# A change to a kernel

A Trainium2 kernel in raw Bass. Each change is traced through the code before it is run; then its result is given, and at the end why.

## The reference

~~~python
import numpy as np
import jax
import jax.numpy as jnp
def _softmax(x, axis=-1):
    return jax.nn.softmax(x, axis=axis)
def _gelu(x):
    return jax.nn.gelu(x, approximate=True)
def _silu(x):
    return jax.nn.silu(x)
def _sigmoid(x):
    return jax.nn.sigmoid(x)
def _layernorm(x, axis=-1, eps=1e-05):
    m = jnp.mean(x, axis=axis, keepdims=True)
    v = jnp.var(x, axis=axis, keepdims=True)
    return (x - m) / jnp.sqrt(v + eps)
def _scatter_add(tgt, idx, src, axis=0):
    return tgt.at[idx].add(src)
def _segment_sum(src, seg, n):
    return jax.ops.segment_sum(src, seg, n)
kernel_name = 'mk_rec_standalone_d1_rec_r8_078547'
def setup_inputs(seed: int=0):
    np.random.seed(seed)
    _w = jnp.asarray
    def _rec_inputs():
        import jax
        import jax.numpy as jnp
        _rk = jax.random.key(seed)
        r_inputs = -4.11716e-05 + 1 * jax.random.normal(jax.random.fold_in(_rk, 1), (2048, 64, 256), jnp.float32)
        return r_inputs
    r_inputs = _rec_inputs()
    def _L0_rec_setup():
        import jax, jax.numpy as jnp
        import numpy as np
        B, N, D = (1024, 64, 256)
        key = jax.random.key(seed)
        inputs = jax.random.normal(key, (B, N, D), dtype=jnp.float32)
        return {'inputs': inputs}
    _L0_rec_all = _L0_rec_setup()
    _L0_rec_in = {k: v for k, v in _L0_rec_all.items() if k in ()}
    del _L0_rec_all
    return {'r_inputs': r_inputs}
def reference(r_inputs):
    import jax
    import jax.numpy as jnp
    def _L0_rec_ref(inputs):
        import jax, jax.numpy as jnp
        import numpy as np
        B, N, D = (1024, 64, 256)
        Z = jnp.einsum('bnd,bmd->bnm', inputs, inputs)
        n = inputs.shape[1]
        li, lj = jnp.tril_indices(n, k=-1)
        return Z[:, li, lj]
    y = _L0_rec_ref(r_inputs)
    return y
_drawn_inputs = setup_inputs
def setup_inputs(seed=0):
    import zlib
    import numpy as np
    out = dict(_drawn_inputs(seed))
    spreads = {}
    factors = {}
    for name, (base, spread) in spreads.items():
        noise = np.random.default_rng([zlib.crc32(name.encode()), seed]).standard_normal(out[name].shape)
        drawn = base * np.exp(spread * noise) if base else spread * noise
        out[name] = jnp.asarray(drawn.astype(out[name].dtype))
    for name, factor in factors.items():
        out[name] = (out[name] * factor).astype(out[name].dtype)
    return out
~~~

## The kernel

This version passes the check below.

~~~python
from contextlib import ExitStack
import concourse.bass as bass
from concourse import mybir
F32 = mybir.dt.float32
NOT_EQUAL = mybir.AluOpType.not_equal
PARTS = 128
HALF = PARTS // 2
BLOCK = 32
QUADRANTS = PARTS // BLOCK
SIDES = 2
def first_column(i):
    return i * (i - 1) // 2
def gram_lower_triangle(nc: bass.Bass, x: bass.AP, y: bass.AP):
    BATCHES, ROWS, DIM = x.shape
    PACKED = y.shape[1]
    JOINED = ROWS // BLOCK
    CHUNKS = DIM // BLOCK
    SLOTS = 2
    TILE = QUADRANTS * SIDES * SLOTS
    PER_SIDE = QUADRANTS * SLOTS
    GROUP = SIDES * PARTS
    TILES = GROUP // TILE
    GROUPS = BATCHES // GROUP
    IN_RING = 8
    TURNED_RING = 2
    SETS = 2
    BANKS = 4
    BANK_ROWS = 4
    PART_ROWS = BANKS * BANK_ROWS
    PARTS_OF_TRIANGLE = ROWS // PART_ROWS
    ARRAY_TILES = QUADRANTS * SIDES
    AHEAD = TURNED_RING
    GIVEN_BY_TILES = TILES // SETS
    GIVEN_A_GROUP = GIVEN_BY_TILES + 2 * (PARTS_OF_TRIANGLE // SETS)
    x_pairs = x.rearrange("b (i r) d -> (b i) (r d)", r=JOINED)
    with ExitStack() as stack:
        def sbuf(name, shape):
            return stack.enter_context(nc.sbuf_tensor(name, shape, F32))
        def semaphore(name):
            return stack.enter_context(nc.semaphore(name))
        x_in = sbuf("x_in", [PARTS, IN_RING, SIDES * SLOTS, JOINED * DIM])
        x_turned = sbuf("x_turned", [PARTS, TURNED_RING, SIDES * SLOTS, CHUNKS, ROWS])
        products = sbuf("products", [PARTS, ROWS, PARTS])
        packed_rows = sbuf("packed_rows", [PARTS, SIDES, PACKED])
        identity = sbuf("identity", [PARTS, PARTS])
        bank_sets = [stack.enter_context(nc.psum_tensor(f"bank_set{s}", [PARTS, BANKS, 2 * BANK_ROWS, ROWS], F32))
                     for s in range(SETS)]
        loaded = [semaphore(f"loaded{k}") for k in range(IN_RING)]
        turned = semaphore("turned")
        multiplied = semaphore("multiplied")
        given_back = [semaphore(f"set_given_back{s}") for s in range(SETS)]
        unpaired = semaphore("unpaired")
        stored = semaphore("stored")
        zeroed = semaphore("zeroed")
        identity_ready = semaphore("identity_ready")
        block = stack.enter_context(nc.Block())
        def rows_of(part, packer):
            first = part * PART_ROWS + packer * (PART_ROWS // 2)
            return range(max(1, first), first + PART_ROWS // 2)
        def pack(engine, copy, packer, group, part):
            engine.wait_ge(unpaired, group * PARTS_OF_TRIANGLE + (part + 1))
            for i in rows_of(part, packer):
                at = i % PART_ROWS
                row = bank_sets[part % SETS][:, at // BANK_ROWS].rearrange("p (r s) j -> p r s j", s=SIDES)
                last = copy(packed_rows[:, :, first_column(i):first_column(i) + i],
                            row[:, at % BANK_ROWS, :, 0:i])
            last.then_inc(given_back[part % SETS], 1)
        @block.sync
        def _(sync):
            with sync.Fori(0, BATCHES // (TILE * IN_RING)) as lap:
                for k in range(IN_RING):
                    sync.wait_ge(turned, lap * IN_RING + (k + 1))
                    first = (lap * IN_RING + k) * (TILE * BLOCK)
                    sync.dma_start(x_in[:, k], x_pairs[bass.ds(first, TILE * BLOCK)].rearrange(
                        "(k p) e -> p k e", p=PARTS)).then_inc(loaded[k], 16)
        @block.gpsimd
        def _(pool):
            pool.sem_inc(turned, IN_RING)
            pool.sem_inc(multiplied, TURNED_RING * ARRAY_TILES)
            pool.sem_inc(given_back[0], 1)
            pool.sem_inc(given_back[1], 1)
            pool.sem_inc(stored, 1)
            nc.gpsimd.memset(identity[:], 0.0).then_inc(zeroed, 1)
            pool.wait_ge(zeroed, 1)
            nc.gpsimd.affine_select(
                out=identity[:], in_=identity[:], compare_op=NOT_EQUAL, fill=1.0, base=0, pattern=[[-1, PARTS]],
                channel_multiplier=1).then_inc(identity_ready, 1)
        @block.vector
        def _(dve):
            def turn(group, t):
                k = t % IN_RING
                laps = TILES // IN_RING
                dve.wait_ge(loaded[k], (group * laps + t // IN_RING + 1) * 16)
                dve.wait_ge(multiplied, (group * TILES + (t + 1)) * ARRAY_TILES)
                nc.vector.transpose(
                    x_turned[:, t % TURNED_RING].rearrange("p k c (i r) -> p k r c i", r=JOINED),
                    x_in[:, k].rearrange("p k (r c d) -> p k r c d", r=JOINED, c=CHUNKS)).then_inc(turned, 1)
            def pack_group(group):
                dve.wait_ge(stored, group * (SIDES * 16) + 1)
                for part in range(PARTS_OF_TRIANGLE):
                    pack(dve, nc.vector.tensor_copy, 1, group, part)
            for t in range(AHEAD):
                turn(0, t)
            with dve.Fori(0, GROUPS - 1) as group:
                for t in range(AHEAD, TILES + AHEAD):
                    turn(group, t)
                pack_group(group)
            for t in range(AHEAD, TILES):
                turn(GROUPS - 1, t)
            pack_group(GROUPS - 1)
        @block.tensor
        def _(pe):
            def multiply(group, q, s):
                pe.wait_ge(given_back[s], group * GIVEN_A_GROUP + q + 1)
                pe.wait_ge(turned, group * TILES + q * SETS + (IN_RING + s + 1))
                for slot in range(SLOTS):
                    for c in range(CHUNKS):
                        for g in range(QUADRANTS):
                            for side in range(SIDES):
                                rows = x_turned[g * BLOCK:(g + 1) * BLOCK, s, side * SLOTS + slot, c, :]
                                done = nc.tensor.matmul(
                                    bank_sets[s][side * HALF:(side + 1) * HALF, g, slot, :], rows, rows,
                                    start=c == 0, stop=c == CHUNKS - 1)
                                if slot == SLOTS - 1 and c == CHUNKS - 1:
                                    done.then_inc(multiplied, 1)
            def unpair(group, part):
                s = part % SETS
                if part == 0:
                    for other in range(SETS):
                        pe.wait_ge(given_back[other], group * GIVEN_A_GROUP + (GIVEN_BY_TILES + 1))
                elif part >= SETS:
                    pe.wait_ge(given_back[s], group * GIVEN_A_GROUP + (GIVEN_BY_TILES + 2 * (part // SETS) + 1))
                for i in range(max(1, part * PART_ROWS), (part + 1) * PART_ROWS):
                    at = i % PART_ROWS
                    last = nc.tensor.transpose(
                        bank_sets[s][:, at // BANK_ROWS].rearrange("p (r s) j -> p r (s j)", s=SIDES)[:, at % BANK_ROWS],
                        products[:, i, :], identity[:])
                last.then_inc(unpaired, 1)
            pe.wait_ge(identity_ready, 1)
            with pe.Fori(0, GROUPS) as group:
                with pe.Fori(0, TILES // SETS) as q:
                    for s in range(SETS):
                        multiply(group, q, s)
                for part in range(PARTS_OF_TRIANGLE):
                    unpair(group, part)
        @block.scalar
        def _(act):
            def keep(group, q, s):
                act.wait_ge(multiplied, (group * TILES + q * SETS + (TURNED_RING + s + 1)) * ARRAY_TILES)
                nc.scalar.copy(
                    products[:, :, bass.ds((q * SETS + s) * PER_SIDE, PER_SIDE)].rearrange(
                        "p i (b g) -> p i b g", g=QUADRANTS),
                    bank_sets[s][:, :, 0:SLOTS, :].rearrange("p g b i -> p i b g")).then_inc(given_back[s], 1)
            def store(group):
                for s in range(SETS):
                    act.wait_ge(given_back[s], group * GIVEN_A_GROUP + (GIVEN_A_GROUP + 1))
                rows = y[bass.ds(group * GROUP, GROUP)].rearrange("(t s u) c -> s t u c", s=SIDES, u=PER_SIDE)
                for side in range(SIDES):
                    act.dma_start(rows[side], packed_rows[:, side, :]).then_inc(stored, 16)
            with act.Fori(0, GROUPS) as group:
                with act.Fori(0, TILES // SETS) as q:
                    for s in range(SETS):
                        keep(group, q, s)
                act.wait_ge(stored, group * (SIDES * 16) + 1)
                for part in range(PARTS_OF_TRIANGLE):
                    pack(act, nc.scalar.copy, 0, group, part)
                store(group)
            act.wait_ge(stored, GROUPS * (SIDES * 16) + 1)
def kernel(r_inputs):
    import numpy as np
    from concourse import bacc
    from concourse.bass_utils import run_bass_kernel_spmd
    x = np.ascontiguousarray(r_inputs)
    batches, rows, _ = x.shape
    nc = bacc.Bacc("TRN2", target_bir_lowering=False, num_devices=1)
    x_dram = nc.dram_tensor("x_dram", x.shape, F32, kind="ExternalInput").ap()
    y_dram = nc.dram_tensor("y_dram", (batches, rows * (rows - 1) // 2), F32, kind="ExternalOutput").ap()
    gram_lower_triangle(nc, x_dram, y_dram)
    result = run_bass_kernel_spmd(nc, [{"x_dram": x}], core_ids=[0])
    return result.results[0]["y_dram"]
~~~

## The check

Each version is built for the chip and then run in the instruction-level simulator with its race detector on. The run must end, and the outputs must be finite and agree with the reference within bounds. A version can fail by a data race, a semaphore race, a deadlock, NaN or inf, wrong values, a read of memory that it has not written, or a refusal by the build. The simulator fills memory that was never written with NaN and refuses most reads of bytes that still belong to an earlier tile.

## Change 1, to the kernel above

~~~diff
--- before.py
+++ after.py
@@ -13,159 +13,198 @@
 def gram_lower_triangle(nc: bass.Bass, x: bass.AP, y: bass.AP):
     BATCHES, ROWS, DIM = x.shape
     PACKED = y.shape[1]
-    JOINED = ROWS // BLOCK
+    JOINED = 8
     CHUNKS = DIM // BLOCK
     SLOTS = 2
-    TILE = QUADRANTS * SIDES * SLOTS
-    PER_SIDE = QUADRANTS * SLOTS
+    PER_QUADRANT = SIDES * SLOTS
+    TILE = QUADRANTS * PER_QUADRANT
+    TILES = BATCHES // TILE
+    PER_SIDE = TILE // SIDES
     GROUP = SIDES * PARTS
-    TILES = GROUP // TILE
     GROUPS = BATCHES // GROUP
+    GROUP_TILES = GROUP // TILE
     IN_RING = 8
-    TURNED_RING = 2
     SETS = 2
     BANKS = 4
-    BANK_ROWS = 4
-    PART_ROWS = BANKS * BANK_ROWS
-    PARTS_OF_TRIANGLE = ROWS // PART_ROWS
+    BANK_SLOTS = 8
     ARRAY_TILES = QUADRANTS * SIDES
-    AHEAD = TURNED_RING
-    GIVEN_BY_TILES = TILES // SETS
-    GIVEN_A_GROUP = GIVEN_BY_TILES + 2 * (PARTS_OF_TRIANGLE // SETS)
-    x_pairs = x.rearrange("b (i r) d -> (b i) (r d)", r=JOINED)
+    PAIRS = TILES // SETS
+    GROUP_PAIRS = GROUP_TILES // SETS
+    PAIR_ROWS = ROWS // GROUP_PAIRS
+    BANK_ROWS = PAIR_ROWS // BANKS
+    LAST_PARTS = 4
+    LAST_ROWS = ROWS // LAST_PARTS
+    LAST_BANK_ROWS = LAST_ROWS // BANKS
+    STEP = 2
+    x_rows = x.rearrange("b (i r) d -> (b i) (r d)", r=JOINED)
     with ExitStack() as stack:
         def sbuf(name, shape):
             return stack.enter_context(nc.sbuf_tensor(name, shape, F32))
         def semaphore(name):
             return stack.enter_context(nc.semaphore(name))
-        x_in = sbuf("x_in", [PARTS, IN_RING, SIDES * SLOTS, JOINED * DIM])
-        x_turned = sbuf("x_turned", [PARTS, TURNED_RING, SIDES * SLOTS, CHUNKS, ROWS])
-        products = sbuf("products", [PARTS, ROWS, PARTS])
-        packed_rows = sbuf("packed_rows", [PARTS, SIDES, PACKED])
+        x_in = sbuf("x_in", [PARTS, IN_RING, JOINED * DIM])
+        x_turned = sbuf("x_turned", [PARTS, SETS, CHUNKS, PER_QUADRANT * ROWS])
+        products = sbuf("products", [PARTS, 2 * ROWS, PARTS])
+        packed_rows = sbuf("packed_rows", [PARTS, 2, SIDES, PACKED])
+        staged_rows = sbuf("staged_rows", [PARTS, PAIR_ROWS, PARTS])
         identity = sbuf("identity", [PARTS, PARTS])
-        bank_sets = [stack.enter_context(nc.psum_tensor(f"bank_set{s}", [PARTS, BANKS, 2 * BANK_ROWS, ROWS], F32))
+        bank_sets = [stack.enter_context(nc.psum_tensor(f"bank_set{s}", [PARTS, BANKS, BANK_SLOTS, ROWS], F32))
                      for s in range(SETS)]
         loaded = [semaphore(f"loaded{k}") for k in range(IN_RING)]
-        turned = semaphore("turned")
-        multiplied = semaphore("multiplied")
+        turned = [semaphore(f"turned{s}") for s in range(SETS)]
         given_back = [semaphore(f"set_given_back{s}") for s in range(SETS)]
+        multiplied = [semaphore(f"multiplied{s}") for s in range(SETS)]
         unpaired = semaphore("unpaired")
-        stored = semaphore("stored")
+        last_unpaired = semaphore("last_unpaired")
+        last_packed = [semaphore("last_packed_by_scalar"), semaphore("last_packed_by_vector")]
+        stored = [semaphore(f"stored{b}") for b in range(2)]
         zeroed = semaphore("zeroed")
         identity_ready = semaphore("identity_ready")
         block = stack.enter_context(nc.Block())
-        def rows_of(part, packer):
-            first = part * PART_ROWS + packer * (PART_ROWS // 2)
-            return range(max(1, first), first + PART_ROWS // 2)
-        def pack(engine, copy, packer, group, part):
-            engine.wait_ge(unpaired, group * PARTS_OF_TRIANGLE + (part + 1))
-            for i in rows_of(part, packer):
-                at = i % PART_ROWS
-                row = bank_sets[part % SETS][:, at // BANK_ROWS].rearrange("p (r s) j -> p r s j", s=SIDES)
-                last = copy(packed_rows[:, :, first_column(i):first_column(i) + i],
-                            row[:, at % BANK_ROWS, :, 0:i])
-            last.then_inc(given_back[part % SETS], 1)
+        def pack_row(copy, group, i, bank, slot, s):
+            return copy(packed_rows[:, group % 2, :, first_column(i):first_column(i) + i],
+                        bank_sets[s][:, bank, slot:slot + SIDES, 0:i])
+        def pack_last(engine, copy, packer):
+            group = GROUPS - 1
+            banks = range(packer * (BANKS // 2), (packer + 1) * (BANKS // 2))
+            for part in range(LAST_PARTS):
+                engine.wait_ge(last_unpaired, part + 1)
+                for bank in banks:
+                    for r in range(LAST_BANK_ROWS):
+                        i = part * LAST_ROWS + bank * LAST_BANK_ROWS + r
+                        if i > 0:
+                            last = pack_row(copy, group, i, bank, r * SIDES, part % SETS)
+                last.then_inc(last_packed[packer], 1)
         @block.sync
         def _(sync):
-            with sync.Fori(0, BATCHES // (TILE * IN_RING)) as lap:
-                for k in range(IN_RING):
-                    sync.wait_ge(turned, lap * IN_RING + (k + 1))
-                    first = (lap * IN_RING + k) * (TILE * BLOCK)
-                    sync.dma_start(x_in[:, k], x_pairs[bass.ds(first, TILE * BLOCK)].rearrange(
-                        "(k p) e -> p k e", p=PARTS)).then_inc(loaded[k], 16)
+            for t in range(TILES):
+                k = t % IN_RING
+                if t >= IN_RING:
+                    sync.wait_ge(turned[t % SETS], ((t - IN_RING) // SETS + 2) * STEP)
+                sync.dma_start(x_in[:, k], x_rows[t * PARTS:(t + 1) * PARTS]).then_inc(loaded[k], 16)
+            group = GROUPS - 1
+            rows = y[group * GROUP:(group + 1) * GROUP].rearrange("(q s) c -> q s c", s=SIDES)
+            for part in range(LAST_PARTS):
+                for packer in range(2):
+                    sync.wait_ge(last_packed[packer], part + 1)
+                columns = slice(first_column(max(1, part * LAST_ROWS)), first_column((part + 1) * LAST_ROWS))
+                sync.dma_start(rows[:, :, columns], packed_rows[:, group % 2, :, columns]).then_inc(stored[group % 2], 16)
+            for b in range(2):
+                sync.wait_ge(stored[b], ((GROUPS - 1 - b) // 2 + (1 if b != group % 2 else LAST_PARTS)) * 16)
         @block.gpsimd
         def _(pool):
-            pool.sem_inc(turned, IN_RING)
-            pool.sem_inc(multiplied, TURNED_RING * ARRAY_TILES)
-            pool.sem_inc(given_back[0], 1)
-            pool.sem_inc(given_back[1], 1)
-            pool.sem_inc(stored, 1)
+            for s in range(SETS):
+                pool.sem_inc(turned[s], STEP)
+                pool.sem_inc(given_back[s], 2 * STEP)
             nc.gpsimd.memset(identity[:], 0.0).then_inc(zeroed, 1)
             pool.wait_ge(zeroed, 1)
             nc.gpsimd.affine_select(
                 out=identity[:], in_=identity[:], compare_op=NOT_EQUAL, fill=1.0, base=0, pattern=[[-1, PARTS]],
                 channel_multiplier=1).then_inc(identity_ready, 1)
+            for pair in range(GROUP_PAIRS, PAIRS):
+                group = pair // GROUP_PAIRS - 1
+                first_row = group % 2 * ROWS + pair % GROUP_PAIRS * PAIR_ROWS
+                if pair % GROUP_PAIRS == 0:
+                    for s in range(SETS):
+                        pool.wait_ge(given_back[s], (pair + 2) * STEP - s * (STEP // 2))
+                if pair > GROUP_PAIRS:
+                    pool.wait_ge(unpaired, pair - GROUP_PAIRS)
+                nc.gpsimd.tensor_copy(staged_rows[:], products[:, first_row:first_row + PAIR_ROWS, :]).then_inc(
+                    given_back[1], STEP // 2)
         @block.vector
         def _(dve):
-            def turn(group, t):
-                k = t % IN_RING
-                laps = TILES // IN_RING
-                dve.wait_ge(loaded[k], (group * laps + t // IN_RING + 1) * 16)
-                dve.wait_ge(multiplied, (group * TILES + (t + 1)) * ARRAY_TILES)
+            for t in range(TILES):
+                k, s, pair = t % IN_RING, t % SETS, t // SETS
+                dve.wait_ge(loaded[k], (t // IN_RING + 1) * 16)
+                if pair > 0:
+                    dve.wait_ge(multiplied[s], pair * ARRAY_TILES)
                 nc.vector.transpose(
-                    x_turned[:, t % TURNED_RING].rearrange("p k c (i r) -> p k r c i", r=JOINED),
-                    x_in[:, k].rearrange("p k (r c d) -> p k r c d", r=JOINED, c=CHUNKS)).then_inc(turned, 1)
-            def pack_group(group):
-                dve.wait_ge(stored, group * (SIDES * 16) + 1)
-                for part in range(PARTS_OF_TRIANGLE):
-                    pack(dve, nc.vector.tensor_copy, 1, group, part)
-            for t in range(AHEAD):
-                turn(0, t)
-            with dve.Fori(0, GROUPS - 1) as group:
-                for t in range(AHEAD, TILES + AHEAD):
-                    turn(group, t)
-                pack_group(group)
-            for t in range(AHEAD, TILES):
-                turn(GROUPS - 1, t)
-            pack_group(GROUPS - 1)
+                    x_turned[:, s].rearrange("p c (b r) -> p r c b", r=JOINED),
+                    x_in[:, k].rearrange("p (r c d) -> p r c d", r=JOINED, c=CHUNKS)).then_inc(turned[s], STEP)
+            pack_last(dve, nc.vector.tensor_copy, 1)
         @block.tensor
         def _(pe):
-            def multiply(group, q, s):
-                pe.wait_ge(given_back[s], group * GIVEN_A_GROUP + q + 1)
-                pe.wait_ge(turned, group * TILES + q * SETS + (IN_RING + s + 1))
+            def multiply(step, s):
+                pe.wait_ge(given_back[s], step)
+                pe.wait_ge(turned[s], step)
                 for slot in range(SLOTS):
                     for c in range(CHUNKS):
                         for g in range(QUADRANTS):
                             for side in range(SIDES):
-                                rows = x_turned[g * BLOCK:(g + 1) * BLOCK, s, side * SLOTS + slot, c, :]
+                                at = (slot * SIDES + side) * ROWS
+                                rows = x_turned[g * BLOCK:(g + 1) * BLOCK, s, c, at:at + ROWS]
                                 done = nc.tensor.matmul(
                                     bank_sets[s][side * HALF:(side + 1) * HALF, g, slot, :], rows, rows,
                                     start=c == 0, stop=c == CHUNKS - 1)
                                 if slot == SLOTS - 1 and c == CHUNKS - 1:
-                                    done.then_inc(multiplied, 1)
-            def unpair(group, part):
+                                    done.then_inc(multiplied[s], 1)
+            def unpair(out, row):
+                return nc.tensor.transpose(out.rearrange("p s j -> p (s j)"), row, identity[:])
+            first = 2 * STEP
+            last_of_first_group = first + GROUP_PAIRS * STEP
+            with pe.Fori(first, last_of_first_group, STEP) as step:
+                for s in range(SETS):
+                    multiply(step, s)
+            pe.wait_ge(identity_ready, 1)
+            with pe.Fori(last_of_first_group, first + PAIRS * STEP, STEP) as step:
+                for s in range(SETS):
+                    multiply(step, s)
+                for w in range(PAIR_ROWS):
+                    slot = SLOTS + w % BANK_ROWS * SIDES
+                    last = unpair(bank_sets[1][:, w // BANK_ROWS, slot:slot + SIDES], staged_rows[:, w])
+                last.then_inc(unpaired, 1)
+            group = GROUPS - 1
+            for part in range(LAST_PARTS):
                 s = part % SETS
                 if part == 0:
                     for other in range(SETS):
-                        pe.wait_ge(given_back[other], group * GIVEN_A_GROUP + (GIVEN_BY_TILES + 1))
+                        pe.wait_ge(given_back[other], first + PAIRS * STEP - other * (STEP // 2))
                 elif part >= SETS:
-                    pe.wait_ge(given_back[s], group * GIVEN_A_GROUP + (GIVEN_BY_TILES + 2 * (part // SETS) + 1))
-                for i in range(max(1, part * PART_ROWS), (part + 1) * PART_ROWS):
-                    at = i % PART_ROWS
-                    last = nc.tensor.transpose(
-                        bank_sets[s][:, at // BANK_ROWS].rearrange("p (r s) j -> p r (s j)", s=SIDES)[:, at % BANK_ROWS],
-                        products[:, i, :], identity[:])
-                last.then_inc(unpaired, 1)
-            pe.wait_ge(identity_ready, 1)
-            with pe.Fori(0, GROUPS) as group:
-                with pe.Fori(0, TILES // SETS) as q:
-                    for s in range(SETS):
-                        multiply(group, q, s)
-                for part in range(PARTS_OF_TRIANGLE):
-                    unpair(group, part)
+                    for packed in last_packed:
+                        pe.wait_ge(packed, part - SETS + 1)
+                for w in range(LAST_ROWS):
+                    if part * LAST_ROWS + w > 0:
+                        slot = w % LAST_BANK_ROWS * SIDES
+                        last = unpair(bank_sets[s][:, w // LAST_BANK_ROWS, slot:slot + SIDES],
+                                      products[:, group % 2 * ROWS + part * LAST_ROWS + w])
+                last.then_inc(last_unpaired, 1)
         @block.scalar
         def _(act):
-            def keep(group, q, s):
-                act.wait_ge(multiplied, (group * TILES + q * SETS + (TURNED_RING + s + 1)) * ARRAY_TILES)
-                nc.scalar.copy(
-                    products[:, :, bass.ds((q * SETS + s) * PER_SIDE, PER_SIDE)].rearrange(
-                        "p i (b g) -> p i b g", g=QUADRANTS),
-                    bank_sets[s][:, :, 0:SLOTS, :].rearrange("p g b i -> p i b g")).then_inc(given_back[s], 1)
+            def keep(pair, s):
+                group, in_group = pair // GROUP_PAIRS, pair % GROUP_PAIRS * SETS + s
+                act.wait_ge(multiplied[s], (pair + 1) * ARRAY_TILES)
+                return nc.scalar.copy(
+                    products[:, group % 2 * ROWS:(group % 2 + 1) * ROWS,
+                             in_group * PER_SIDE:(in_group + 1) * PER_SIDE].rearrange(
+                        "p i (g b) -> p i g b", b=SLOTS),
+                    bank_sets[s][:, :, 0:SLOTS, :].rearrange("p g b i -> p i g b"))
             def store(group):
-                for s in range(SETS):
-                    act.wait_ge(given_back[s], group * GIVEN_A_GROUP + (GIVEN_A_GROUP + 1))
-                rows = y[bass.ds(group * GROUP, GROUP)].rearrange("(t s u) c -> s t u c", s=SIDES, u=PER_SIDE)
-                for side in range(SIDES):
-                    act.dma_start(rows[side], packed_rows[:, side, :]).then_inc(stored, 16)
-            with act.Fori(0, GROUPS) as group:
-                with act.Fori(0, TILES // SETS) as q:
-                    for s in range(SETS):
-                        keep(group, q, s)
-                act.wait_ge(stored, group * (SIDES * 16) + 1)
-                for part in range(PARTS_OF_TRIANGLE):
-                    pack(act, nc.scalar.copy, 0, group, part)
-                store(group)
-            act.wait_ge(stored, GROUPS * (SIDES * 16) + 1)
+                rows = y[group * GROUP:(group + 1) * GROUP].rearrange("(q s) c -> q (s c)", s=SIDES)
+                act.dma_start(rows, packed_rows[:, group % 2].rearrange("p s c -> p (s c)")).then_inc(
+                    stored[group % 2], 16)
+            for pair in range(PAIRS):
+                keep(pair, 0).then_inc(given_back[0], STEP)
+                group = pair // GROUP_PAIRS - 1
+                first_row = pair % GROUP_PAIRS * PAIR_ROWS
+                if group < 0:
+                    keep(pair, 1).then_inc(given_back[1], STEP if pair < GROUP_PAIRS - 1 else STEP // 2)
+                    continue
+                if first_row == 0 and group > 0:
+                    act.wait_ge(given_back[0], (pair + 3) * STEP)
+                    store(group - 1)
+                if first_row == 0 and group >= 2:
+                    act.wait_ge(stored[group % 2], group // 2 * 16)
+                act.wait_ge(unpaired, pair - GROUP_PAIRS + 1)
+                keep(pair, 1)
+                for w in range(PAIR_ROWS):
+                    if first_row + w > 0:
+                        last = pack_row(nc.scalar.copy, group, first_row + w, w // BANK_ROWS,
+                                        SLOTS + w % BANK_ROWS * SIDES, 1)
+                last.then_inc(given_back[1], STEP // 2)
+            act.wait_ge(given_back[1], (PAIRS + 2) * STEP - STEP // 2)
+            store(GROUPS - 2)
+            act.wait_ge(stored[(GROUPS - 1) % 2], (GROUPS - 1) // 2 * 16)
+            pack_last(act, nc.scalar.copy, 0)
 def kernel(r_inputs):
     import numpy as np
     from concourse import bacc
~~~

### Trace

1. Hunks in order.
 - Constants: JOINED 2→8, TILES 128, GROUP_TILES 16, PAIRS 64, GROUP_PAIRS 8, PAIR_ROWS 8, BANK_ROWS 2, LAST_ROWS 16, LAST_BANK_ROWS 4, STEP 2.
 - Buffers: `x_in`, `x_turned` reshaped; `products` and `packed_rows` doubled by group parity; new `staged_rows`.
 - Semaphores: `turned`, `multiplied` per set; `stored` per buffer; new `last_unpaired`, `last_packed`.
 - `pack_row`/`pack_last` replace `pack`.
 - Sync: unrolled loads, plus the last group's stores.
 - Pool: initial increments changed, staging copies added.
 - Vector: unrolled turns, then `pack_last`; the `stored` wait is gone.
 - PE: Fori by STEP, interleaved transposes, final parts.
 - Scalar: keep, pack and store interleaved.

2. Space per partition: x_in 65536, x_turned 16384, products 65536, packed_rows 32256, staged 4096, identity 512. The sum is 184320 bytes, 180 KiB, below the 208 KiB usable. PSUM is two sets of 4 banks of 2 KiB, all 8 banks.

3. Layout. Partition p of a tile holds batch p//8, rows 8(p%8)+r. The 32x32 transposes write `(b r)`, position b*8+r, which is batch_in_quadrant*64+row. PE reads `at = (slot * SIDES + side) * ROWS`, so the batch is 4g+2slot+side. `keep` writes column in_group*8+2g+slot = q, giving batch 2q+side. The stores use "(q s) c", the same mapping. Values agree.

4. Loads. At t=8, sync waits turned[0]>=4: 2 initial plus turn 0's 2. At t=10 it waits for 6, which is turn 2. At t=127: ((119)//2+2)*2=122 on turned[1], reached by turn 119 (2+60*2). The x_in ring is closed, and loaded[k] never has two transfers in flight.

5. Can an unordered initial increment satisfy turned[0]>=4 wrongly? The first turns no longer wait on a value that the pool gives. Turn 2 still needs multiplied[0]>=8, which needs PE to pass turned[0]>=4. Before that only the pool's 2 and turn 0's 2 exist, so both are needed. No alternative set reaches 4.

6. given_back[0] is 4+2 per keep; pair p needs 4+2p. given_back[1]: 4, plus 14 for pairs 0 to 6, plus 1 for pair 7 = 19. Pool's copy for pair 8 makes 20, and PE asks 4+16=20. Pair 9 asks 22: 20 plus scalar's 1 and pool's 1. Pool copy 10 needs unpaired>=2, which is after PE passed 22, so no surplus can stand in. End value is 19+112=131, and PE asks 132-1=131. Counts close, with no cycle seen.

7. Products reuse. Pool at pair 16 waits given_back[0]>=36 and given_back[1]>=35, reached by keep(15,0) and the pack of pair 15, so group 1 is complete. Does keep(16,0) overwrite rows that pool copy 15 still reads? multiply(15,1) waited for 34 = 33 plus copy 15, and PE's later multiply(16,0) gates that keep. Closed. `staged_rows` is protected by unpaired>=pair-8.

8. PSUM in the steady loop. Transposes write set 1 slots 2 to 5, and matmuls slots 0 and 1. Scalar waits `unpaired` before `keep(pair, 1)`, so no read meets a PE write. The Trainium skill's PSUM page says a first_mm clears bits and not data; the accumulations in slots 0 and 1 have finished before the transposes. Different row tiles in one bank are its warning; the following 128-row transpose uses the whole array.

9. Steady packed_rows reuse. At pair 8(g+1), act waits given_back[0]>=(pair+3)*2, value 38 at pair 16 and reached by keep(16,0), so earlier packs are complete, then runs `store(group - 1)`. For group 2 it waits stored[0]>=16 (store 0), for group 5 stored[1]>=32 (stores 1, 3), for group 6 stored[0]>=48 (stores 0, 2, 4). All the steady packing is by scalar, which holds these waits.

10. The last group. Group 7 uses buffer 1, whose previous tenant is group 5. `store(5)` is issued by act at pair 56 and increments stored[1] to 48. Who waits for that 48? Act does: `act.wait_ge(stored[(GROUPS - 1) % 2], (GROUPS - 1) // 2 * 16)`, just before its own `pack_last(act, nc.scalar.copy, 0)`.

11. Is the Vector half of `pack_last` behind the same wait? Its only wait is `engine.wait_ge(last_unpaired, part + 1)`. For part 0, PE increments last_unpaired after given_back[0]>=132 and given_back[1]>=131. These come from keep(63,0) and the pack of pair 63. Act issued store(5) before them but has not yet waited for its completion: between pair 56 and that point its `stored` wait is only on stored[0]>=48. Act's waits on unpaired, multiplied and given_back say nothing about the DMA.

12. Another path? Sync waits on `stored` only at its end. Pool and PE never wait on it. Part 2 on PE waits both last_packed>=1, so scalar's wait covers Vector from part 2 on. For parts 0 and 1 Vector writes packed_rows[:, 1, :, columns of rows 8..15 and 24..31] with nothing ordering it after store(5)'s read of all 4032 elements. The original had `dve.wait_ge(stored, ...)` in `pack_group`; that line left with the block. The skill's DMA page says only the full completion increment shows that a transfer is done, so issue order from act does not help.

13. Remaining tail. Parts 0 to 3 alternate sets; scalar reads banks 0 and 1, Vector banks 2 and 3, so these do not collide. Part 2 waits last_packed>=1 and part 3 waits 2. Final sums: stored[0] 4*16=64, stored[1] (3+4)*16=112, as asked. Sync's increments cannot satisfy act's 48, because they need scalar's last_packed, which comes after that wait.

14. Weighing: layout, space, counts and deadlock all close. One pair of SBUF accesses stays open on every schedule: store(5) reading buffer 1 and Vector's first two last-group parts writing it. In time the DMA is probably long finished, so values would likely be right, but a race detector that goes by synchronisation should report it. The forecast is a data race.

Verdict before the run: it fails with a data race (chance of passing: 13 in 100).

### Result

The version failed with a data race.

~~~text
RaceCondition: Single-core race (core 0)
WRITE(packed_rows) without proper synchronization with prior op READ(packed_rows) that updates stored1 to 48, but this WRITE only waited on stored1 >= 32. The prior op is SDMA packets on HWDGE queue of Activation (qActDynamicHW) engines 0,1,2,3,4,5,6,7,8,9,10,11,12,13,14,15 (#5 on engine 0).
Prior Instruction I-2153 : ACT DMACopy wait:S[set_given_back0]>=118 out=[dt.float32@y_dram_set+2580480:[[4032, 128], [1, 4032]]] in=[dt.float32@packed_rows_set+4032:[[8064, 128], [1, 4032]]] queue=qActDynamicHW mode=Copy oob_is_err=True cce_op=AluOpType.bypass single_packet=False ant_dge_precooked=True  update:S[stored1]+=16
Current Instruction I-835 : DVE TensorCopy wait:S[last_unpaired]>=1 out=[dt.float32@packed_rows_set+4060:[[8064, 128], [2016, 2], [1, 8]]] in=[dt.float32@bank_set0_set+1024:[[2048, 128], [64, 2], [1, 8]]] 
~~~

## Trying a fix

Step 11 found this. I-2153 is `store(5)` raising stored1 to 48; I-835 is Vector's part 0 write behind `last_unpaired` >= 1, which inherits only Scalar's earlier wait for 32. Vector needs its own wait for 48 before `pack_last`, covering parts 0 and 1.

~~~diff
--- before.py
+++ after.py
@@ -122,4 +122,5 @@
                     x_turned[:, s].rearrange("p c (b r) -> p r c b", r=JOINED),
                     x_in[:, k].rearrange("p (r c d) -> p r c d", r=JOINED, c=CHUNKS)).then_inc(turned[s], STEP)
+            dve.wait_ge(stored[(GROUPS - 1) % 2], (GROUPS - 1) // 2 * 16)
             pack_last(dve, nc.vector.tensor_copy, 1)
         @block.tensor
~~~

Stores 1, 3 and 5 give exactly 48, so the wait covers the whole read. `store(5)` needs no Vector tail work, so no cycle forms. Sync's later increments of `stored[1]` need Vector's `last_packed`, hence follow this wait. Final counts stay 64 and 112, and no space is added. The remaining risk is a second fault in the tail that this race hid; steps 13's bank and count checks speak against it. Chance of passing: 90 in 100.

The patched version passed the check.

The run confirms that VectorE's own wait for 48 closes the race with no deadlock; the patched version was not run on a chip. The patch cures the fault and keeps the change whole. It orders only VectorE's `pack_last` writes after `store(5)`, an order that part 0 needs anyway, so no needed overlap is lost. The same wait could stand inside `pack_last`, where it would cover both packers.

## Why change 1 failed

The deciding rule, from the Trainium skill's DMA page, is that only the full completion increment shows a transfer done, so an engine that rewrites the buffer is safe with that count, waited for or inherited, and issue order does not replace it. Before the change, `dve.wait_ge(stored, ...)` in `pack_group` gave VectorE its own.

The hazard is real on a chip: a late read would store group 7 values in group 5's rows. About eight pairs of work separate the two, so visible damage is likely rare; not run.

The trace in hindsight. The forecast of a data race was right. Steps 11 and 12 decided it and hold: they found the `stored` wait on ScalarE alone and no other path to VectorE before part 2. The patched version leaves the `given_back` counts, the `staged_rows` reuse and the PSUM sharing unchanged and passes, which settles the simulator's view of those doubts. Step 8 could have closed the row-tile doubt among matmuls more directly: each bank `g` receives matmuls only from row tile `g`. No second fault showed.

To carry over. When a double-buffered store's reuse wait stands on one engine and a tail path lets a second engine write the same buffer, check that the second engine waits for, or inherits, the full completion count of the last DMA that read it.
